# Decayed linear attention with gated output, then top-2 expert feed-forward layer

A Trainium2 kernel in raw Bass, and a series of changes to it. Each change is traced through the code, then its result is given.

Raw engine programs run one layer on 1024 tokens: a first norm, 32 attention heads, an output projection with residual, a second norm, and eight experts with top-2 routing. Each head is a `phase`, in which the tensor engine projects one head while it attends to the previous one in eight chunks; phases 4 to 31 run in hardware loops of two. Operands of the projection, routing and expert matmuls are split into high and low float32r parts, so that `three` forms each such product from three matmuls. Buffers in SBUF and PSUM banks are fixed and reused, and counting semaphores such as `proj_ready`, `kn_ready`, `y_done` and `xl_ready` order every use across engines. After the heads, vector, scalar and tensor walk four groups of two tiles through residual, norm, transpose and split, and then alternate on routing and expert tiles.

## The inputs

The reference program's inputs, by name, type and shape:

~~~text
L0_attn_hidden_states: float32 [1, 1024, 512]
L0_attn_qkv_w: float32 [12288, 512]
L0_attn_out_w: float32 [512, 4096]
L0_attn_gate_w: float32 [4096, 512]
L0_attn_norm_w: float32 [4096]
L0_ffn_W_gate: float32 [512, 8]
L0_ffn_b_gate: float32 [8]
L0_ffn_W_e: float32 [8, 512, 512]
L0_ffn_b_e: float32 [8, 512]
~~~

## The kernel

This version passes the check below.

~~~python
from contextlib import ExitStack
import numpy as np
import concourse.bass as bass
from concourse import mybir
from concourse.alu_op_type import AluOpType as ALU
F32 = mybir.dt.float32
F32R = mybir.dt.float32r
ACT = mybir.ActivationFunctionType
AX_X = mybir.AxisListType.X
P = 128
TOKENS, HID = 1024, 512
HEADS, HD = 32, 128
EXPERTS, TOP_K = 8, 2
EPS = 1e-5
TILES = TOKENS // P
HC = HID // P
HALF = TOKENS // 2
WCOLS = 3 * HD + 2 * HD
V0 = 3 * HD
BANKS = 6
ORDER = [("q", 0), ("k", 0), ("q", 1), ("k", 1), ("g", 0), ("g", 1)]
COL = {"q": 0, "k": HD, "g": 2 * HD}
PIECES = BANKS * HC // TILES
MASK, QD, KD, BD, NW = 0, HD, 2 * HD, 2 * HD + 1, 2 * HD + 2
CCOLS = 2 * HD + 3
KVN = TILES - 1
LAST = HEADS + 2
FIRST = 4
class Phase:
    def __init__(self, base, reg=None):
        self.base, self.reg, self.half = base, reg, base % 2
    def times(self, n, plus=0):
        c = n * self.base + plus
        return c if self.reg is None else self.reg * (2 * n) + c
    def pair(self, n, plus=0):
        c = n * (self.base // 2) + plus
        return c if self.reg is None else self.reg * n + c
    def flags(self):
        if self.reg is not None:
            return True, True, self.half == 1, True
        g = self.base
        return 1 <= g <= HEADS, g < HEADS, self.half == 1 and 3 <= g < HEADS, g >= 2
def need(eng, semaphore, value):
    if not isinstance(value, int) or value > 0:
        eng.wait_ge(semaphore, value)
def layer(nc, x, weights, experts, head_consts, w_gate, b_gate, b_exp, tri, out):
    with ExitStack() as ctx:
        def sb(name, shape, dt=F32):
            return ctx.enter_context(nc.sbuf_tensor(name, shape, dt))
        def psum(name):
            return ctx.enter_context(nc.psum_tensor(name, [P, 512], F32))
        def sem(name):
            return ctx.enter_context(nc.semaphore(name))
        xs = sb("xs", [P, TILES, HID])
        yacc = sb("yacc", [P, TILES, HID])
        xh = sb("xh", [P, HC, TOKENS], F32R)
        xl = sb("xl", [P, HC, TOKENS], F32R)
        raw = [sb(f"raw{j}", [P, HC, WCOLS]) for j in range(2)]
        wh = [sb(f"wh{j}", [P, HC, WCOLS], F32R) for j in range(2)]
        wl = [sb(f"wl{j}", [P, HC, WCOLS], F32R) for j in range(2)]
        qT = [sb(f"qT{j}", [P, TOKENS]) for j in range(2)]
        kT = [sb(f"kT{j}", [P, TOKENS]) for j in range(2)]
        gT = [sb(f"gT{j}", [P, TOKENS]) for j in range(2)]
        qdT = [sb(f"qdT{j}", [P, TOKENS]) for j in range(2)]
        v = sb("v", [P, TILES, 2 * HD])
        cst = [sb(f"cst{j}", [P, CCOLS]) for j in range(2)]
        kn = sb("kn", [P, HD])
        pm = sb("pm", [P, P])
        kv = [sb(f"kv{j}", [P, HD]) for j in range(2)]
        sq = [sb(f"sq{j}", [P, HALF]) for j in range(2)]
        gt = [sb(f"gt{j}", [P, HALF]) for j in range(2)]
        gh = [sb(f"gh{j}", [P, TOKENS], F32R) for j in range(2)]
        gl = [sb(f"gl{j}", [P, TOKENS], F32R) for j in range(2)]
        sqacc = sb("sqacc", [P, TOKENS])
        ident = sb("ident", [P, P])
        ones = sb("ones", [P, 2])
        stats = sb("stats", [P, TILES, 6])
        mv = sb("mv", [P, TILES, 2])
        var = sb("var", [P, TILES])
        root = sb("root", [P, TILES])
        inv = sb("inv", [P, TILES])
        tmp = sb("tmp", [P, TILES])
        rstd = sb("rstd", [P, TILES])
        rs = sb("rs", [P, TILES])
        negm = sb("negm", [P, TILES])
        wgh = sb("wgh", [P, HC, P], F32R)
        wgl = sb("wgl", [P, HC, P], F32R)
        bg = sb("bg", [EXPERTS, 1])
        tri_sb = sb("tri_sb", [P, EXPERTS, EXPERTS])
        lg = sb("lg", [P, TILES // 2, EXPERTS])
        more = sb("more", [P, TILES // 2, EXPERTS, EXPERTS])
        same = sb("same", [P, TILES // 2, EXPERTS, EXPERTS])
        rank = sb("rank", [P, TILES, EXPERTS])
        route = sb("route", [P, EXPERTS, TILES])
        bias = [v[:, 2 * j:2 * j + 2, :].rearrange("p a b -> p (a b)") for j in range(2)]
        z, relu = gt, sq
        wg = qT[0][:, 0:HC * P].rearrange("p (c n) -> p c n", c=HC)
        lgT = qT[1][0:EXPERTS, :]
        ps_proj = [psum(f"ps_proj{j}") for j in range(2)]
        ps_vo = psum("ps_vo")
        ps_t = psum("ps_t")
        ps_s = psum("ps_s")
        ps_kv = psum("ps_kv")
        ps_o = [psum(f"ps_o{j}") for j in range(2)]
        ps_out = [ps_vo, ps_proj[0], ps_proj[1], ps_kv]
        x_in = [sem(f"x_in{t}") for t in range(TILES)]
        raw_in = [sem(f"raw_in{j}") for j in range(2)]
        cst_in = [sem(f"cst_in{j}") for j in range(2)]
        small_in = sem("small_in")
        bias_in = [sem(f"bias_in{j}") for j in range(2)]
        out_sent = sem("out_sent")
        ident_made = sem("ident_made")
        zeroed = sem("zeroed")
        yacc_zeroed = sem("yacc_zeroed")
        var_ready = sem("var_ready")
        root_ready = sem("root_ready")
        xn_ready = sem("xn_ready")
        xt_done = sem("xt_done")
        xh_ready = sem("xh_ready")
        xl_ready = sem("xl_ready")
        w_hi = [sem(f"w_hi{j}") for j in range(2)]
        w_lo = [sem(f"w_lo{j}") for j in range(2)]
        wg_hi = sem("wg_hi")
        wg_lo = sem("wg_lo")
        proj_done = sem("proj_done")
        proj_ready = sem("proj_ready")
        qd_ready = sem("qd_ready")
        v_done = sem("v_done")
        v_ready = sem("v_ready")
        t_done = sem("t_done")
        kn_ready = sem("kn_ready")
        s_done = sem("s_done")
        pm_ready = sem("pm_ready")
        kv_done = sem("kv_done")
        kv_ready = sem("kv_ready")
        o_done = sem("o_done")
        sq_ready = sem("sq_ready")
        sq_added = sem("sq_added")
        gt_ready = sem("gt_ready")
        gh_ready = sem("gh_ready")
        gl_ready = sem("gl_ready")
        y_done = sem("y_done")
        y_added = sem("y_added")
        y_scaled = sem("y_scaled")
        y_based = sem("y_based")
        x2_ready = sem("x2_ready")
        norm_ready = sem("norm_ready")
        rs_ready = sem("rs_ready")
        logit_ready = sem("logit_ready")
        logit_turned = sem("logit_turned")
        rms_done = sem("rms_done")
        logit_done = sem("logit_done")
        routed = sem("routed")
        f_done = sem("f_done")
        z_ready = sem("z_ready")
        relu_ready = sem("relu_ready")
        f_added = sem("f_added")
        step = sem("step")
        block = ctx.enter_context(nc.Block())
        G1 = TILES // 2
        G2 = 2
        GROUPS = TILES // G2
        SPLITS = HC * (LAST // 2)
        def expert_splits(e):
            return SPLITS + HC * (e // 2 + e % 2)
        def loop(engine):
            return nc.Fori(0, (HEADS - FIRST) // 2, engines=[engine], hint_back_edge=True)
        @block.sync
        def _(sp):
            for t in range(G1):
                sp.dma_start(xs[:, t, :], x[t * P:(t + 1) * P, :]).then_inc(x_in[t], 16)
            sp.dma_start(raw[0][:, :, :], weights[0]).then_inc(raw_in[0], 16)
            for t in range(G1, TILES):
                sp.dma_start(xs[:, t, :], x[t * P:(t + 1) * P, :]).then_inc(x_in[t], 16)
            sp.dma_start(raw[1][:, :, :], weights[1]).then_inc(raw_in[1], 16)
            sp.dma_start(bg[:, :], b_gate).then_inc(small_in, 16)
            sp.dma_start(tri_sb[:, :, :], tri).then_inc(small_in, 16)
            def phase(g):
                attend, project, goes_out, before = g.flags()
                j = g.half
                if project:
                    if before:
                        need(sp, gl_ready, g.times(2, -2))
                    sp.dma_start(cst[j][:, :], head_consts[g.times(1)]).then_inc(cst_in[j], 16)
                    need(sp, w_lo[j], g.pair(HC, HC))
                    sp.dma_start(raw[j][:, :, :], weights[g.times(1, 2)]).then_inc(raw_in[j], 16)
            for g in range(FIRST):
                phase(Phase(g))
            with loop(mybir.EngineType.SP) as r:
                phase(Phase(FIRST, r))
                phase(Phase(FIRST + 1, r))
            sp.wait_ge(o_done, 2 * (HEADS - 1))
            sp.dma_start(wg, w_gate).then_inc(small_in, 16)
            sp.wait_ge(o_done, 2 * HEADS)
            sp.dma_start(bias[0], b_exp[0].broadcast_to([P, HID])).then_inc(bias_in[0], 16)
            sp.wait_ge(w_lo[1], SPLITS)
            sp.dma_start(raw[1][:, :, 0:HID], experts[1]).then_inc(raw_in[1], 16)
            for e in range(EXPERTS):
                if e + 1 < EXPERTS:
                    need(sp, z_ready, TILES * e)
                    sp.dma_start(bias[(e + 1) % 2], b_exp[e + 1].broadcast_to([P, HID])).then_inc(bias_in[(e + 1) % 2], 16)
                if e + 2 < EXPERTS:
                    sp.wait_ge(w_lo[e % 2], expert_splits(e))
                    sp.dma_start(raw[e % 2][:, :, 0:HID], experts[e + 2]).then_inc(raw_in[e % 2], 16)
            for t in range(TILES):
                sp.wait_ge(f_added, TILES * (EXPERTS - 1) + t + 1)
                sp.dma_start(out[t * P:(t + 1) * P, :], xs[:, t, :]).then_inc(out_sent, 16)
            sp.wait_ge(out_sent, 16 * TILES)
        @block.gpsimd
        def _(pool):
            nc.gpsimd.memset(ident[:, :], 0.0).then_inc(ident_made, 1)
            pool.wait_ge(ident_made, 1)
            nc.gpsimd.affine_select(out=ident[:, :], in_=ident[:, :], compare_op=ALU.not_equal, fill=1.0,
                                    base=0, pattern=[[-1, P]], channel_multiplier=1).then_inc(ident_made, 1)
            nc.gpsimd.memset(ones[:, :], 1.0).then_inc(zeroed, 1)
            nc.gpsimd.memset(sqacc[:, :], 0.0).then_inc(zeroed, 1)
            for c in range(HC):
                pool.wait_ge(w_hi[0], c + 1)
                nc.gpsimd.tensor_tensor(wl[0][:, c, :], raw[0][:, c, :], wh[0][:, c, :].bitcast(F32),
                                        ALU.subtract).then_inc(w_lo[0], 1)
            pool.wait_ge(zeroed, 2)
            pool.wait_ge(xt_done, TILES)
            nc.gpsimd.memset(yacc[:, :, :], 0.0).then_inc(yacc_zeroed, 1)
            def add_squares(g, head, k):
                pool.wait_ge(sq_ready, g.times(2, 2 * head + k + 1))
                need(pool, sq_added, g.times(2, 2 * head + k))
                cols = slice(k * HALF, (k + 1) * HALF)
                nc.gpsimd.tensor_tensor(sqacc[:, cols], sqacc[:, cols], sq[k][:, :], ALU.add).then_inc(sq_added, 1)
            def phase(g):
                attend, project, goes_out, before = g.flags()
                j = g.half
                if before:
                    add_squares(g, -2, 1)
                if project:
                    pool.wait_ge(cst_in[j], g.pair(16, 16))
                    for k in range(2):
                        pool.wait_ge(proj_ready, g.times(BANKS, 2 * k + 1))
                        cols = slice(k * HALF, (k + 1) * HALF)
                        nc.gpsimd.tensor_tensor(
                            qdT[j][:, cols].rearrange("p (c i) -> p c i", i=P),
                            qT[j][:, cols].rearrange("p (c i) -> p c i", i=P),
                            cst[j][:, QD:QD + P].unsqueeze(1).broadcast_to([P, HALF // P, P]),
                            ALU.mult).then_inc(qd_ready, 1)
                if attend:
                    add_squares(g, -1, 0)
            for g in range(FIRST):
                phase(Phase(g))
            with loop(mybir.EngineType.Pool) as r:
                phase(Phase(FIRST, r))
                phase(Phase(FIRST + 1, r))
            for g in (HEADS, HEADS + 1):
                phase(Phase(g))
            for t in range(TILES):
                pool.wait_ge(y_scaled, t + 1)
                nc.gpsimd.tensor_tensor(xs[:, t, :], xs[:, t, :], yacc[:, t, :], ALU.add).then_inc(y_based, 1)
            for n in range(EXPERTS * TILES):
                t = n % TILES
                pool.wait_ge(relu_ready, n + 1)
                if n >= TILES:
                    pool.wait_ge(f_added, n - TILES + 1)
                else:
                    pool.wait_ge(xn_ready, TILES + t + 1)
                nc.gpsimd.tensor_tensor(xs[:, t, :], xs[:, t, :], relu[n % 2][:, :], ALU.add).then_inc(f_added, 1)
        @block.scalar
        def _(act):
            def roots(cols, count):
                act.wait_ge(var_ready, count)
                nc.scalar.activation(root[:, cols], var[:, cols], ACT.Sqrt).then_inc(root_ready, 1)
            def x_hi(n):
                t = n % TILES
                act.wait_ge(xt_done, n + 1)
                nc.scalar.activation(xh[:, :, t * P:(t + 1) * P],
                                     ps_o[n % 2][:, :].rearrange("p (c i) -> p c i", i=P),
                                     ACT.Copy).then_inc(xh_ready, 1)
            def w_hi_chunk(j, c, cols=WCOLS):
                nc.scalar.activation(wh[j][:, c, 0:cols], raw[j][:, c, 0:cols], ACT.Copy).then_inc(w_hi[j], 1)
            def phase(g):
                attend, project, goes_out, before = g.flags()
                j = g.half
                prev = 1 - j
                def squares(head, k):
                    act.wait_ge(o_done, g.times(2, 2 * head + k + 1))
                    need(act, sq_added, g.times(2, 2 * head + k - 1))
                    nc.scalar.activation(sq[k][:, :], ps_o[k][:, :], ACT.Square).then_inc(sq_ready, 1)
                def gated_hi(head, k):
                    m = (j + head) % 2
                    act.wait_ge(gt_ready, g.times(2, 2 * head + k + 1))
                    nc.scalar.activation(gh[m][:, k * HALF:(k + 1) * HALF], gt[k][:, :], ACT.Copy,
                                         scale=cst[m][:, NW:NW + 1]).then_inc(gh_ready, 1)
                for s in range(TILES):
                    if attend:
                        if s == 0:
                            act.wait_ge(cst_in[prev], g.pair(16, 16 * j))
                        act.wait_ge(t_done, g.times(TILES, s + 1 - TILES))
                        nc.scalar.activation(kn[:, :], ps_t[:, 0:HD], ACT.Copy,
                                             scale=cst[prev][:, KD:KD + 1]).then_inc(kn_ready, 1)
                    if project and j == 0 and s >= 1:
                        act.wait_ge(v_done, g.pair(TILES, s))
                        nc.scalar.activation(v[:, s - 1, :], ps_vo[:, 0:2 * HD], ACT.Silu).then_inc(v_ready, 1)
                    if g.reg is None and g.base == 0 and s == 2:
                        for t in range(G1, TILES):
                            x_hi(t)
                    if before and s == 0:
                        squares(-2, 1)
                    if before and s == 1:
                        if j == 0:
                            need(act, y_done, g.pair(TILES, -TILES))
                        gated_hi(-2, 1)
                    if attend and s == 4:
                        squares(-1, 0)
                    if attend and s == 5:
                        if goes_out:
                            act.wait_ge(y_done, g.pair(TILES, 4 - TILES))
                        gated_hi(-1, 0)
                    if project:
                        for b, (what, th) in enumerate(ORDER):
                            if (HC * b + HC - 1) // PIECES != s:
                                continue
                            act.wait_ge(proj_done, g.times(BANKS, b + 1))
                            if what == "g" and before:
                                act.wait_ge(gt_ready, g.times(2, -2))
                            dst = {"q": qT, "k": kT, "g": gT}[what][j][:, th * HALF:(th + 1) * HALF]
                            src = ps_proj[b % 2][:, :]
                            if what == "g":
                                nc.scalar.activation(dst, src, ACT.Tanh, scale=0.5).then_inc(proj_ready, 1)
                            else:
                                nc.scalar.activation(dst, src, ACT.Silu).then_inc(proj_ready, 1)
                    if s % 2 == 0 and g.times(1) is not None and (g.reg is not None or g.base + 1 < LAST):
                        if s == 0:
                            act.wait_ge(raw_in[prev], g.pair(16, 16 + 16 * j))
                            if j == 1:
                                act.wait_ge(v_done, g.pair(TILES, TILES))
                            elif before:
                                act.wait_ge(proj_done, g.times(BANKS))
                                need(act, y_done, g.pair(TILES, -TILES))
                        w_hi_chunk(prev, s // 2)
                if project and j == 0:
                    act.wait_ge(v_done, g.pair(TILES, TILES))
                    nc.scalar.activation(v[:, TILES - 1, :], ps_vo[:, 0:2 * HD], ACT.Silu).then_inc(v_ready, 1)
            roots(slice(0, G1), 1)
            act.wait_ge(raw_in[0], 16)
            for c in range(HC):
                w_hi_chunk(0, c)
                x_hi(c)
            roots(slice(G1, TILES), 2)
            for g in range(FIRST):
                phase(Phase(g))
            with loop(mybir.EngineType.Activation) as r:
                phase(Phase(FIRST, r))
                phase(Phase(FIRST + 1, r))
            for g in (HEADS, HEADS + 1):
                phase(Phase(g))
            roots(slice(0, TILES), 3)
            act.wait_ge(small_in, 3 * 16)
            nc.scalar.activation(wgh[:, :, :], wg, ACT.Copy).then_inc(wg_hi, 1)
            act.wait_ge(rs_ready, 1)
            def scale_y(t):
                nc.scalar.activation(yacc[:, t, :], yacc[:, t, :], ACT.Copy,
                                     scale=rs[:, t:t + 1]).then_inc(y_scaled, 1)
            def x2_norm(m):
                roots(slice(m * G2, (m + 1) * G2), 4 + m)
                act.wait_ge(norm_ready, m + 1)
                for t in range(m * G2, (m + 1) * G2):
                    nc.scalar.activation(yacc[:, t, :], xs[:, t, :], ACT.Identity, bias=negm[:, t:t + 1],
                                         scale=rstd[:, t:t + 1]).then_inc(xn_ready, 1)
            def logits(k):
                act.wait_ge(logit_done, k + 1)
                nc.scalar.activation(lgT[:, k * HALF:(k + 1) * HALF], ps_s[0:EXPERTS, :], ACT.Identity,
                                     bias=bg[:, :]).then_inc(logit_ready, 1)
            def weigh(e, t):
                n = TILES * e + t
                if e == 0 and t % (TILES // 2) == 0:
                    act.wait_ge(routed, 2 * t // TILES + 1)
                act.wait_ge(z_ready, n + 1)
                if n >= 2:
                    act.wait_ge(f_added, n - 1)
                nc.scalar.activation(relu[n % 2][:, :], z[n % 2][:, :], ACT.Relu,
                                     scale=route[:, e, t:t + 1]).then_inc(relu_ready, 1)
            def w_hi_expert(e, c):
                j = e % 2
                if c == 0:
                    act.wait_ge(raw_in[j], 16 * (LAST // 2 + e // 2 + e % 2))
                    if e >= 2:
                        act.wait_ge(f_done, TILES * (e - 1))
                    else:
                        act.wait_ge(y_done, TILES * HEADS // 2)
                w_hi_chunk(j, c, HID)
            for t in range(3):
                scale_y(t)
            for m in range(GROUPS):
                for t in range(2 * m + 3, min(2 * m + 5, TILES)):
                    scale_y(t)
                x2_norm(m)
                for t in range(m * G2, (m + 1) * G2):
                    x_hi(TILES + t)
                if m == 2:
                    logits(0)
                if m >= 2:
                    w_hi_expert(1, m - 2)
            for t in range(TILES):
                if t in (1, 3):
                    w_hi_expert(1, 2 + t // 2)
                if t == TILES // 2:
                    logits(1)
                weigh(0, t)
            for e in range(1, EXPERTS):
                for t in range(TILES):
                    if t % 2 == 0 and e + 1 < EXPERTS:
                        w_hi_expert(e + 1, t // 2)
                    weigh(e, t)
        @block.vector
        def _(dve):
            links = [0]
            def link(ins):
                links[0] += 1
                ins.then_inc(step, 1)
                dve.wait_ge(step, links[0])
            def inverse_root(cols, count, dst):
                dve.wait_ge(root_ready, count)
                link(nc.vector.reciprocal(inv[:, cols], root[:, cols]))
                link(nc.vector.tensor_tensor(tmp[:, cols], inv[:, cols], inv[:, cols], ALU.mult))
                link(nc.vector.tensor_tensor(tmp[:, cols], tmp[:, cols], var[:, cols], ALU.mult))
                link(nc.vector.tensor_scalar(tmp[:, cols], tmp[:, cols], -0.5, 1.5, ALU.mult, ALU.add))
                link(nc.vector.tensor_tensor(dst[:, cols], inv[:, cols], tmp[:, cols], ALU.mult))
            def norm_stats(t):
                link(nc.vector.bn_stats(stats[:, t, :], xs[:, t, :]))
                link(nc.vector.bn_aggr(mv[:, t, :], stats[:, t, :]))
            def variances(cols):
                nc.vector.tensor_scalar(var[:, cols], mv[:, cols, 1], EPS, None, ALU.add).then_inc(var_ready, 1)
            def normalise(cols, count):
                inverse_root(cols, count, rstd)
                for t in range(cols.start, cols.stop):
                    nc.vector.tensor_scalar(yacc[:, t, :], xs[:, t, :], mv[:, t, 0:1], rstd[:, t:t + 1],
                                            ALU.subtract, ALU.mult).then_inc(xn_ready, 1)
            def x_lo(n):
                t = n % TILES
                dve.wait_ge(xh_ready, n + 1)
                cols = slice(t * P, (t + 1) * P)
                nc.vector.tensor_tensor(xl[:, :, cols], ps_o[n % 2][:, :].rearrange("p (c i) -> p c i", i=P),
                                        xh[:, :, cols].bitcast(F32), ALU.subtract).then_inc(xl_ready, 1)
            def w_lo_chunk(j, c, count, cols=WCOLS):
                dve.wait_ge(w_hi[j], count)
                nc.vector.tensor_tensor(wl[j][:, c, 0:cols], raw[j][:, c, 0:cols],
                                        wh[j][:, c, 0:cols].bitcast(F32), ALU.subtract).then_inc(w_lo[j], 1)
            def phase(g):
                attend, project, goes_out, before = g.flags()
                j = g.half
                prev = 1 - j
                def gated(head, k):
                    m = (j + head) % 2
                    dve.wait_ge(sq_ready, g.times(2, 2 * head + k + 1))
                    dve.wait_ge(proj_ready, g.times(BANKS, BANKS * head + 5 + k))
                    nc.vector.scalar_tensor_tensor(gt[k][:, :], gT[m][:, k * HALF:(k + 1) * HALF], 1.0,
                                                   ps_o[k][:, :], ALU.add, ALU.mult).then_inc(gt_ready, 1)
                def gated_lo(head, k):
                    m = (j + head) % 2
                    cols = slice(k * HALF, (k + 1) * HALF)
                    dve.wait_ge(gh_ready, g.times(2, 2 * head + k + 1))
                    nc.vector.scalar_tensor_tensor(gl[m][:, cols], gt[k][:, :], cst[m][:, NW:NW + 1],
                                                   gh[m][:, cols].bitcast(F32),
                                                   ALU.mult, ALU.subtract).then_inc(gl_ready, 1)
                def add_y(t):
                    if g.reg is None and g.base == 3 and t == 0:
                        dve.wait_ge(yacc_zeroed, 1)
                    dve.wait_ge(y_done, g.pair(TILES, t + 1 - TILES))
                    nc.vector.tensor_tensor(yacc[:, t, :], yacc[:, t, :], ps_vo[:, :], ALU.add).then_inc(y_added, 1)
                for s in range(TILES):
                    if attend:
                        if s == 0:
                            dve.wait_ge(cst_in[prev], g.pair(16, 16 * j))
                        dve.wait_ge(s_done, g.times(TILES, s + 1 - TILES))
                        nc.vector.tensor_tensor(pm[:, :], ps_s[:, 0:P], cst[prev][:, MASK:MASK + P],
                                                ALU.mult).then_inc(pm_ready, 1)
                    if goes_out and s >= 1:
                        add_y(s - 1)
                    if before and s == 0:
                        gated(-2, 1)
                    if attend and s == 4:
                        gated(-1, 0)
                    if before and s == 1:
                        gated_lo(-2, 1)
                    if attend and s == 5:
                        gated_lo(-1, 0)
                    if attend and s < KVN:
                        dve.wait_ge(kv_done, g.times(KVN, s + 1 - KVN))
                        if s == 0:
                            nc.vector.tensor_copy(kv[1][:, :], ps_kv[:, 0:HD]).then_inc(kv_ready, 1)
                        else:
                            dve.wait_ge(kv_ready, g.times(KVN, s - KVN))
                            nc.vector.scalar_tensor_tensor(kv[(s + 1) % 2][:, :], kv[s % 2][:, :],
                                                           cst[prev][:, BD:BD + 1], ps_kv[:, 0:HD],
                                                           ALU.mult, ALU.add).then_inc(kv_ready, 1)
                    if s % 2 == 1 and (g.reg is not None or g.base + 1 < LAST):
                        c = s // 2
                        w_lo_chunk(prev, c, g.pair(HC, c + 1 + HC * j))
                if goes_out:
                    add_y(TILES - 1)
            first, second = slice(0, G1), slice(G1, TILES)
            for t in range(G1):
                dve.wait_ge(x_in[t], 16)
                norm_stats(t)
            variances(first)
            normalise(first, 1)
            for t in range(G1):
                dve.wait_ge(x_in[G1 + t], 16)
                norm_stats(G1 + t)
                x_lo(t)
            variances(second)
            normalise(second, 2)
            for t in range(G1, TILES):
                x_lo(t)
            for g in range(FIRST):
                phase(Phase(g))
            with loop(mybir.EngineType.DVE) as r:
                phase(Phase(FIRST, r))
                phase(Phase(FIRST + 1, r))
            for g in (HEADS, HEADS + 1):
                phase(Phase(g))
            dve.wait_ge(rms_done, 1)
            nc.vector.tensor_scalar(var[:, :], ps_t[:, 0:2 * TILES:2], 1.0 / (HEADS * HD), EPS,
                                    ALU.mult, ALU.add).then_inc(var_ready, 1)
            inverse_root(slice(0, TILES), 3, rs)
            nc.vector.tensor_scalar(rs[:, :], rs[:, :], 0.5, None, ALU.mult).then_inc(rs_ready, 1)
            dve.wait_ge(rs_ready, 1)
            dve.wait_ge(wg_hi, 1)
            nc.vector.tensor_tensor(wgl[:, :, :], wg, wgh[:, :, :].bitcast(F32), ALU.subtract).then_inc(wg_lo, 1)
            def x2(t):
                dve.wait_ge(y_done, TILES * (HEADS // 2 - 1) + t + 1)
                dve.wait_ge(y_based, t + 1)
                nc.vector.scalar_tensor_tensor(xs[:, t, :], ps_out[t % 4][:, :], rs[:, t:t + 1], xs[:, t, :],
                                               ALU.mult, ALU.add).then_inc(x2_ready, 1)
                dve.wait_ge(x2_ready, t + 1)
            def choose(k):
                n = TILES // 2
                grid = [P, n, EXPERTS, EXPERTS]
                dve.wait_ge(logit_turned, k + 1)
                link(nc.vector.tensor_copy(lg[:, :, :].rearrange("p t e -> p (t e)"), ps_t[:, 0:n * EXPERTS]))
                other = lg[:, :, :].unsqueeze(2).broadcast_to(grid)
                own = lg[:, :, :].unsqueeze(3).broadcast_to(grid)
                link(nc.vector.tensor_tensor(more[:, :, :, :], other, own, ALU.is_gt))
                link(nc.vector.tensor_tensor(same[:, :, :, :], other, own, ALU.is_equal))
                link(nc.vector.tensor_tensor(same[:, :, :, :], same[:, :, :, :],
                                             tri_sb[:, :, :].unsqueeze(1).broadcast_to(grid), ALU.mult))
                link(nc.vector.tensor_tensor(more[:, :, :, :], more[:, :, :, :], same[:, :, :, :], ALU.add))
                link(nc.vector.tensor_reduce(rank[:, k * n:(k + 1) * n, :], more[:, :, :, :], AX_X, ALU.add))
                nc.vector.tensor_scalar(route[:, :, k * n:(k + 1) * n].rearrange("p e t -> p t e"),
                                        rank[:, k * n:(k + 1) * n, :], TOP_K - 0.5, 1.0 / TOP_K,
                                        ALU.is_lt, ALU.mult).then_inc(routed, 1)
            def add_bias(e, t):
                n = TILES * e + t
                if t == 0:
                    dve.wait_ge(bias_in[e % 2], 16 * (e // 2 + 1))
                dve.wait_ge(f_done, n + 1)
                if n >= 2:
                    dve.wait_ge(relu_ready, n - 1)
                nc.vector.tensor_tensor(z[n % 2][:, :], ps_out[n % 4][:, :], bias[e % 2],
                                        ALU.add).then_inc(z_ready, 1)
            def w_lo_expert(e, c):
                w_lo_chunk(e % 2, c, expert_splits(e) - HC + c + 1, HID)
            for m in range(GROUPS):
                cols = slice(m * G2, (m + 1) * G2)
                for t in range(cols.start, cols.stop):
                    x2(t)
                    norm_stats(t)
                variances(cols)
                if m >= 1:
                    for t in range(cols.start - G2, cols.start):
                        x_lo(TILES + t)
                inverse_root(cols, 4 + m, rstd)
                nc.vector.scalar_tensor_tensor(negm[:, cols], mv[:, cols, 0], -1.0, rstd[:, cols],
                                               ALU.mult, ALU.mult).then_inc(norm_ready, 1)
                if m == 2:
                    add_bias(0, 0)
                if m >= 2:
                    w_lo_expert(1, m - 2)
            choose(0)
            for t in range(TILES - G2, TILES):
                x_lo(TILES + t)
            for t in range(1, 5):
                add_bias(0, t)
                if t in (2, 4):
                    w_lo_expert(1, 1 + t // 2)
            choose(1)
            for t in range(5, TILES):
                add_bias(0, t)
            for e in range(1, EXPERTS):
                for t in range(TILES):
                    if t % 2 == 1 and e + 1 < EXPERTS:
                        w_lo_expert(e + 1, t // 2)
                    add_bias(e, t)
        @block.tensor
        def _(pe):
            def three(ps, stat, mov, first, last):
                nc.tensor.matmul(ps, stat[0], mov[1], start=first, stop=False)
                nc.tensor.matmul(ps, stat[0], mov[0], start=False, stop=False)
                return nc.tensor.matmul(ps, stat[1], mov[0], start=False, stop=last)
            def transpose_x(n):
                t = n % TILES
                pe.wait_ge(xn_ready, n + 1)
                if n >= 2:
                    pe.wait_ge(xl_ready, n - 1)
                for c in range(HC):
                    last = nc.tensor.transpose(ps_o[n % 2][:, c * P:(c + 1) * P],
                                               yacc[:, t, c * P:(c + 1) * P], ident[:, :])
                last.then_inc(xt_done, 1)
            def phase(g):
                attend, project, goes_out, before = g.flags()
                j = g.half
                prev = 1 - j
                for s in range(TILES):
                    tile = slice(s * P, (s + 1) * P)
                    if g.reg is None and g.base == 0 and s == 2:
                        for t in range(G1, TILES):
                            transpose_x(t)
                    if attend:
                        if s % 4 == 0:
                            pe.wait_ge(proj_ready, g.times(BANKS, s // 2 + 2 - BANKS))
                        need(pe, kn_ready, g.times(TILES, s - TILES))
                        nc.tensor.transpose(ps_t[:, 0:HD], kT[prev][:, tile], ident[:, :]).then_inc(t_done, 1)
                        need(pe, pm_ready, g.times(TILES, s - TILES))
                        nc.tensor.matmul(ps_s[:, 0:P], kT[prev][:, tile], qT[prev][:, tile],
                                         start=True, stop=True).then_inc(s_done, 1)
                    if project:
                        for n in range(PIECES * s, PIECES * (s + 1)):
                            b, c = n // HC, n % HC
                            what, th = ORDER[b]
                            if g.reg is None and g.base == 0 and c == 0 and b in (0, 2):
                                pe.wait_ge(xl_ready, G1 if b == 0 else TILES)
                            if b == 0:
                                pe.wait_ge(w_lo[j], g.pair(HC, c + 1))
                            if c == 0:
                                need(pe, proj_ready, g.times(BANKS, b - 1))
                            w = slice(COL[what], COL[what] + HD)
                            x0 = slice(th * HALF, (th + 1) * HALF)
                            last = three(ps_proj[b % 2][:, :], (wh[j][:, c, w], wl[j][:, c, w]),
                                         (xh[:, c, x0], xl[:, c, x0]), c == 0, c == HC - 1)
                            if c == HC - 1:
                                last.then_inc(proj_done, 1)
                    if attend:
                        vs = v[:, s, prev * HD:(prev + 1) * HD]
                        if s < KVN:
                            pe.wait_ge(kn_ready, g.times(TILES, s + 1 - TILES))
                            need(pe, kv_ready, g.times(KVN, s - KVN))
                            if s == 1 and j == 1:
                                pe.wait_ge(v_ready, g.pair(TILES, TILES))
                            nc.tensor.matmul(ps_kv[:, 0:HD], kn[:, :], vs, start=True, stop=True).then_inc(kv_done, 1)
                        o = ps_o[s // 4][:, (s % 4) * P:(s % 4 + 1) * P]
                        if s % 4 == 0:
                            need(pe, gt_ready, g.times(2, s // 4 - 3))
                        pe.wait_ge(pm_ready, g.times(TILES, s + 1 - TILES))
                        last = nc.tensor.matmul(o, vs, pm[:, :], start=True, stop=s == 0)
                        if s:
                            pe.wait_ge(kv_ready, g.times(KVN, s - KVN))
                            if s in (1, 4):
                                pe.wait_ge(qd_ready, g.times(2, s // 4 - 1))
                            last = nc.tensor.matmul(o, kv[s % 2][:, :], qdT[prev][:, tile], start=False, stop=True)
                        if s % 4 == 3:
                            last.then_inc(o_done, 1)
                    if project and j == 0:
                        if s == 0:
                            pe.wait_ge(w_lo[0], g.pair(HC, HC))
                            need(pe, y_added, g.pair(TILES, -TILES))
                        else:
                            pe.wait_ge(v_ready, g.pair(TILES, s))
                        for c in range(HC):
                            w = slice(V0, V0 + 2 * HD)
                            last = three(ps_vo[:, 0:2 * HD], (xh[:, c, tile], xl[:, c, tile]),
                                         (wh[0][:, c, w], wl[0][:, c, w]), c == 0, c == HC - 1)
                        last.then_inc(v_done, 1)
                    if goes_out:
                        if s == 0:
                            pe.wait_ge(w_lo[1], g.pair(HC, HC))
                            if project:
                                pe.wait_ge(v_ready, g.pair(TILES, TILES))
                        else:
                            pe.wait_ge(y_added, g.pair(TILES, s - TILES))
                        if s % 4 == 0:
                            pe.wait_ge(gl_ready, g.times(2, s // 4 - 3))
                        for m in range(2):
                            w = slice(V0, V0 + 2 * HD)
                            last = three(ps_vo[:, :].rearrange("p (a b) -> p a b", a=2),
                                         (gh[m][:, tile], gl[m][:, tile]),
                                         (wh[1][:, 2 * m:2 * m + 2, w], wl[1][:, 2 * m:2 * m + 2, w]),
                                         m == 0, m == 1)
                        last.then_inc(y_done, 1)
            pe.wait_ge(ident_made, 2)
            for t in range(G1):
                transpose_x(t)
            for g in range(FIRST):
                phase(Phase(g))
            with loop(mybir.EngineType.PE) as r:
                phase(Phase(FIRST, r))
                phase(Phase(FIRST + 1, r))
            phase(Phase(HEADS))
            def out_tile(t):
                if t == 0:
                    pe.wait_ge(w_lo[1], SPLITS)
                    pe.wait_ge(kv_ready, KVN * HEADS)
                if t % 4 == 0:
                    pe.wait_ge(gl_ready, 2 * HEADS - 1 + t // 4)
                if t >= 4:
                    pe.wait_ge(x2_ready, t - 3)
                tile = slice(t * P, (t + 1) * P)
                w = slice(V0, V0 + 2 * HD)
                for m in range(2):
                    last = three(ps_out[t % 4][:, :].rearrange("p (a b) -> p a b", a=2),
                                 (gh[m][:, tile], gl[m][:, tile]),
                                 (wh[1][:, 2 * m:2 * m + 2, w], wl[1][:, 2 * m:2 * m + 2, w]), m == 0, m == 1)
                last.then_inc(y_done, 1)
            for t in range(2):
                out_tile(t)
            pe.wait_ge(sq_added, 2 * HEADS)
            pe.wait_ge(zeroed, 2)
            pe.wait_ge(kn_ready, HEADS * TILES)
            for t in range(TILES):
                last = nc.tensor.matmul(ps_t[:, 2 * t:2 * t + 2], sqacc[:, t * P:(t + 1) * P], ones[:, :],
                                        start=True, stop=True)
            last.then_inc(rms_done, 1)
            for t in range(2, TILES):
                out_tile(t)
            def expert_tile(e, t):
                n = TILES * e + t
                if t == 0:
                    pe.wait_ge(w_lo[e % 2], expert_splits(e))
                if e == 0:
                    pe.wait_ge(xl_ready, TILES + t + 1)
                if n < 4:
                    pe.wait_ge(x2_ready, TILES - 3 + n)
                else:
                    pe.wait_ge(z_ready, n - 3)
                for c in range(HC):
                    tile = slice(t * P, (t + 1) * P)
                    last = three(ps_out[n % 4][:, :], (xh[:, c, tile], xl[:, c, tile]),
                                 (wh[e % 2][:, c, 0:HID], wl[e % 2][:, c, 0:HID]), c == 0, c == HC - 1)
                last.then_inc(f_done, 1)
            def logits(k):
                if k == 0:
                    pe.wait_ge(wg_lo, 1)
                    pe.wait_ge(pm_ready, HEADS * TILES)
                pe.wait_ge(xl_ready, TILES + (k + 1) * TILES // 2)
                if k:
                    pe.wait_ge(logit_ready, k)
                half = slice(k * HALF, (k + 1) * HALF)
                for c in range(HC):
                    last = three(ps_s[:, :], (wgh[:, c, :], wgl[:, c, :]), (xh[:, c, half], xl[:, c, half]),
                                 c == 0, c == HC - 1)
                last.then_inc(logit_done, 1)
            def turn_logits(k):
                pe.wait_ge(logit_ready, k + 1)
                if k:
                    pe.wait_ge(routed, k)
                for m in range(TILES // 2):
                    last = nc.tensor.transpose(ps_t[:, EXPERTS * m:EXPERTS * (m + 1)],
                                               lgT[:, k * HALF + m * P:k * HALF + (m + 1) * P],
                                               ident[0:EXPERTS, 0:EXPERTS])
                last.then_inc(logit_turned, 1)
            for t in range(3):
                transpose_x(TILES + t)
            expert_tile(0, 0)
            transpose_x(TILES + 3)
            expert_tile(0, 1)
            for t in (4, 5):
                transpose_x(TILES + t)
            logits(0)
            expert_tile(0, 2)
            turn_logits(0)
            transpose_x(TILES + 6)
            expert_tile(0, 3)
            transpose_x(TILES + 7)
            for t in (4, 5):
                expert_tile(0, t)
            logits(1)
            expert_tile(0, 6)
            turn_logits(1)
            expert_tile(0, 7)
            for e in range(1, EXPERTS):
                for t in range(TILES):
                    expert_tile(e, t)
def head_constants():
    layer_idx, n_layers = 1, 32
    base = 1.0 / 2.0 ** (8.0 / HEADS)
    factor = 1.0 - layer_idx / (n_layers - 1 + 1e-05) + 1e-05
    slope = (base ** (np.arange(HEADS) + 1.0) * factor)[:, None, None]
    r = np.arange(P) + 1.0
    diff = r[None, :] - r[:, None]
    mask = np.where(diff >= 0, np.exp(-slope * np.maximum(diff, 0)), 0.0)
    qd = np.broadcast_to(np.exp(-slope * r), (HEADS, P, P))
    kd = np.exp(-slope * (P - r)[:, None])
    bd = np.broadcast_to(np.exp(-slope * P), (HEADS, P, 1))
    return np.concatenate([mask, qd, kd, bd], axis=2).astype(np.float32)
def kernel(**inputs):
    import concourse.bacc as bacc
    from concourse.bass_utils import run_bass_kernel_spmd
    a = {k.split("_", 1)[1]: np.asarray(val) for k, val in inputs.items()}
    x = np.ascontiguousarray(a["attn_hidden_states"]).reshape(TOKENS, HID)
    def transposed(w):
        return w.T.reshape(HC, P, -1).transpose(1, 0, 2)
    qkv = a["attn_qkv_w"].reshape(HEADS, 3, HD, HID)
    gate = a["attn_gate_w"].reshape(HEADS, HD, HID)
    out_w = a["attn_out_w"]
    weights = np.zeros((LAST, P, HC, WCOLS), np.float32)
    for g in range(LAST):
        if g < HEADS:
            weights[g, :, :, 0:HD] = transposed(qkv[g, 0])
            weights[g, :, :, HD:2 * HD] = transposed(qkv[g, 1])
            weights[g, :, :, 2 * HD:3 * HD] = transposed(gate[g])
            if g % 2 == 0:
                weights[g, :, :, V0:V0 + HD] = transposed(qkv[g, 2])
                weights[g, :, :, V0 + HD:V0 + 2 * HD] = transposed(qkv[g + 1, 2])
        if g % 2 == 1 and g >= 3:
            for m in range(2):
                h = g - 3 + m
                w = out_w[:, h * HD:(h + 1) * HD].T
                weights[g, :, 2 * m:2 * m + 2, V0:V0 + 2 * HD] = w.reshape(HD, 2, 2 * HD)
    experts = a["ffn_W_e"].reshape(EXPERTS, HC, P, HID).transpose(0, 2, 1, 3)
    weights[HEADS, :, :, 0:HID] = experts[0]
    w_gate = np.zeros((P, HC, P), np.float32)
    w_gate[:, :, 0:EXPERTS] = a["ffn_W_gate"].reshape(HC, P, EXPERTS).transpose(1, 0, 2)
    norm_w = a["attn_norm_w"].reshape(HEADS, HD, 1)
    consts = np.concatenate([head_constants(), norm_w], axis=2)
    tri = np.broadcast_to(np.tril(np.ones((EXPERTS, EXPERTS), np.float32), -1), (P, EXPERTS, EXPERTS))
    arrays = {
        "x": x, "weights": weights, "experts": experts, "head_consts": consts,
        "w_gate": w_gate, "b_gate": a["ffn_b_gate"].reshape(EXPERTS, 1),
        "b_exp": a["ffn_b_e"].reshape(EXPERTS, 1, HID),
        "tri": tri,
    }
    arrays = {k: np.ascontiguousarray(val) for k, val in arrays.items()}
    nc = bacc.Bacc("TRN2", target_bir_lowering=False, num_devices=1)
    aps = [nc.dram_tensor(k, val.shape, F32, kind="ExternalInput").ap() for k, val in arrays.items()]
    out = nc.dram_tensor("out", (TOKENS, HID), F32, kind="ExternalOutput").ap()
    layer(nc, *aps, out)
    r = run_bass_kernel_spmd(nc, [arrays], core_ids=[0])
    return r.results[0]["out"].reshape(1, TOKENS, HID)
~~~

## The check

Each version is built for the chip and then run in the instruction-level simulator with its race detector on. The run must end, and the outputs must be finite and agree with the reference within bounds. A version can fail by a data race (a PSUM bank conflict among them), a semaphore race, a deadlock, NaN or inf, wrong values, a read of memory that it has not written, or a refusal by the build. The simulator fills memory that was never written with NaN and refuses most reads of bytes that still belong to an earlier tile.

## Change 1, to the kernel above

~~~diff
--- before.py
+++ after.py
@@ -571,8 +571,7 @@
                                                ALU.mult, ALU.mult).then_inc(norm_ready, 1)
                 if m == 2:
                     add_bias(0, 0)
-                if m >= 2:
-                    w_lo_expert(1, m - 2)
+                w_lo_expert(1, m)
             choose(0)
             for t in range(TILES - G2, TILES):
                 x_lo(TILES + t)
~~~

The change makes the vector engine call `w_lo_expert(1, m)` in every pass of its four-group loop, where it called `w_lo_expert(1, m - 2)` in the last two. Two things are to be checked: whether scalar can post each `w_hi[1]` count awaited there without first needing a later `norm_ready`, and whether `w_lo[1]` rises once per chunk, so that `expert_splits` still names finished chunks.

`w_lo_expert(e, c)` waits for `expert_splits(e) - HC + c + 1`. `SPLITS` is 68 and `expert_splits(1)` is 72, so in pass 0 vector waits for `w_hi[1]` at 69, with `x2_ready` at 2 and `norm_ready` at 1. Scalar raises 69 in its own pass 2, through `w_hi_expert(1, m - 2)`. In pass 0 scalar stands in `x_hi(TILES + t)` for `xt_done` 9. The tensor engine issues that transpose behind `for t in range(2, TILES):`, where `out_tile(6)` runs `pe.wait_ge(x2_ready, t - 3)` for 3. The third `x2_ready` comes from `x2(2)` in vector's pass 1, behind the wait for 69. Vector waits for scalar, scalar for tensor, tensor for vector.

As for `w_lo[1]`, the loop now splits chunks 0 to 3, and `w_lo_expert(1, 1 + t // 2)` still repeats 2 and 3. The count would reach 74 in place of 72, so expert 3's wait for 76 would pass two chunks early. That second fault lies in calls behind pass 0, where vector has already stopped for good.

Verdict: it deadlocks.

Result: the version deadlocked.

~~~text
DeadlockException: Deadlock detected!
simulate(): machine quiescent with 45 timeline(s) still parked — deadlock:
  core 0 I-1000: parked on DeviceAcquire { device: Engine { engine: Activation, component: WAIT_STAGE }, role: OTHER, parts: DeviceParts { mask: 65535, mode: 0 } }
  core 0 I-1002: parked on DeviceAcquire { device: Engine { engine: Activation, component: WAIT_STAGE }, role: OTHER, parts: DeviceParts { mask: 65535, mode: 0 } }
  core 0 I-1004: parked on DeviceAcquire { device: Engine { engine: Activation, component: WAIT_STAGE }, role: OTHER, parts: DeviceParts { mask: 65535, mode: 0 } }
  core 0 I-1005: parked on DeviceAcquire { device: Engine { engine: Activation, component: WAIT_STAGE }, role: OTHER, parts: DeviceParts { mask: 65535, mode: 0 } }
[cut]
~~~

## Change 2, to the kernel above

~~~diff
--- before.py
+++ after.py
@@ -160,6 +160,7 @@
         G1 = TILES // 2
         G2 = 2
         GROUPS = TILES // G2
+        SCALED = 3
         SPLITS = HC * (LAST // 2)
         def expert_splits(e):
             return SPLITS + HC * (e // 2 + e % 2)
@@ -251,7 +252,13 @@
             for g in (HEADS, HEADS + 1):
                 phase(Phase(g))
             for t in range(TILES):
-                pool.wait_ge(y_scaled, t + 1)
+                if t < SCALED:
+                    pool.wait_ge(y_scaled, t + 1)
+                else:
+                    pool.wait_ge(rs_ready, 1)
+                    nc.gpsimd.tensor_scalar(yacc[:, t, :], yacc[:, t, :], rs[:, t:t + 1], None,
+                                            ALU.mult).then_inc(y_scaled, 1)
+                    pool.wait_ge(y_scaled, t + 1)
                 nc.gpsimd.tensor_tensor(xs[:, t, :], xs[:, t, :], yacc[:, t, :], ALU.add).then_inc(y_based, 1)
             for n in range(EXPERTS * TILES):
                 t = n % TILES
@@ -385,11 +392,9 @@
                     else:
                         act.wait_ge(y_done, TILES * HEADS // 2)
                 w_hi_chunk(j, c, HID)
-            for t in range(3):
+            for t in range(SCALED):
                 scale_y(t)
             for m in range(GROUPS):
-                for t in range(2 * m + 3, min(2 * m + 5, TILES)):
-                    scale_y(t)
                 x2_norm(m)
                 for t in range(m * G2, (m + 1) * G2):
                     x_hi(TILES + t)
@@ -569,18 +574,16 @@
                 inverse_root(cols, 4 + m, rstd)
                 nc.vector.scalar_tensor_tensor(negm[:, cols], mv[:, cols, 0], -1.0, rstd[:, cols],
                                                ALU.mult, ALU.mult).then_inc(norm_ready, 1)
-                if m == 2:
-                    add_bias(0, 0)
-                if m >= 2:
-                    w_lo_expert(1, m - 2)
-            choose(0)
             for t in range(TILES - G2, TILES):
                 x_lo(TILES + t)
-            for t in range(1, 5):
+            add_bias(0, 0)
+            add_bias(0, 1)
+            choose(0)
+            for t in range(2, 5):
                 add_bias(0, t)
-                if t in (2, 4):
-                    w_lo_expert(1, 1 + t // 2)
+                w_lo_expert(1, t - 2)
             choose(1)
+            w_lo_expert(1, HC - 1)
             for t in range(5, TILES):
                 add_bias(0, t)
             for e in range(1, EXPERTS):
@@ -754,20 +757,18 @@
                                                lgT[:, k * HALF + m * P:k * HALF + (m + 1) * P],
                                                ident[0:EXPERTS, 0:EXPERTS])
                 last.then_inc(logit_turned, 1)
-            for t in range(3):
+            for t in range(4):
                 transpose_x(TILES + t)
             expert_tile(0, 0)
-            transpose_x(TILES + 3)
+            transpose_x(TILES + 4)
             expert_tile(0, 1)
-            for t in (4, 5):
-                transpose_x(TILES + t)
+            transpose_x(TILES + 5)
             logits(0)
+            transpose_x(TILES + 6)
             expert_tile(0, 2)
+            transpose_x(TILES + 7)
             turn_logits(0)
-            transpose_x(TILES + 6)
-            expert_tile(0, 3)
-            transpose_x(TILES + 7)
-            for t in (4, 5):
+            for t in (3, 4, 5):
                 expert_tile(0, t)
             logits(1)
             expert_tile(0, 6)
~~~

The change moves the scaling of `yacc` tiles 3 to 7 from scalar to gpsimd and reorders the routing and first-expert work on vector and tensor. Two things are to be checked: whether each `y_scaled` count, now raised by two engines, names the tile its waiter reads, and whether the reordered waits on `xl_ready`, `logit_turned`, `relu_ready` and `w_hi[1]` can all be met without a cycle.

For tiles 0 to 2 gpsimd waits for `y_scaled` 1 to 3. Its own first increment stands at tile 3, behind the wait for 3, so those counts are scalar's three `scale_y` calls. Scalar has no further call, so counts 4 to 8 are gpsimd's, and `pool.wait_ge(y_scaled, t + 1)` separates each multiply from its add. `rs_ready` precedes the read of `rs`. Beyond those three calls, scalar overwrites a `yacc` tile only after `norm_ready`, which vector raises after `y_based`. Each count names its tile.

Transposes 8 to 15 need `xl_ready` 7 to 14, the last six raised in vector's passes 1 to 3, which no longer contain a wait on `f_done` or `w_hi[1]`. `turn_logits(0)` follows transpose 15 and needs `logit_ready` 1 from scalar's pass 2. `add_bias(0, 0)` and `add_bias(0, 1)` need no `relu_ready`; after `choose(0)`, `weigh(0, 0)` to `weigh(0, 2)` supply 1 to 3 for tiles 2 to 4. `w_hi[1]` 69 and 70 come in passes 2 and 3, 71 and 72 before `weigh(0, 1)` and `weigh(0, 3)`. Scalar's `logits(1)` stands behind `weigh(0, 3)` and so needs `z_ready` 4, raised before `choose(1)`. All waits are met.

Verdict: it passes the check.

Result: the version passed the check.

## Change 3, on top of change 2

~~~diff
--- before.py
+++ after.py
@@ -64,8 +64,8 @@
         qdT = [sb(f"qdT{j}", [P, TOKENS]) for j in range(2)]
         v = sb("v", [P, TILES, 2 * HD])
         cst = [sb(f"cst{j}", [P, CCOLS]) for j in range(2)]
-        kn = sb("kn", [P, HD])
-        pm = sb("pm", [P, P])
+        kn_sb = sb("kn", [P, HD])
+        pm_sb = sb("pm", [P, P])
         kv = [sb(f"kv{j}", [P, HD]) for j in range(2)]
         sq = [sb(f"sq{j}", [P, HALF]) for j in range(2)]
         gt = [sb(f"gt{j}", [P, HALF]) for j in range(2)]
@@ -164,6 +164,9 @@
         SPLITS = HC * (LAST // 2)
         def expert_splits(e):
             return SPLITS + HC * (e // 2 + e % 2)
+        def chunk_buffers(project):
+            own = (ps_t, ps_s, kn_sb, pm_sb)
+            return [own] if project else [own, (ps_proj[0], ps_proj[1], kT[0][:, 0:HD], kT[0][:, HD:HD + P])]
         def loop(engine):
             return nc.Fori(0, (HEADS - FIRST) // 2, engines=[engine], hint_back_edge=True)
         @block.sync
@@ -299,7 +302,9 @@
                         if s == 0:
                             act.wait_ge(cst_in[prev], g.pair(16, 16 * j))
                         act.wait_ge(t_done, g.times(TILES, s + 1 - TILES))
-                        nc.scalar.activation(kn[:, :], ps_t[:, 0:HD], ACT.Copy,
+                        turns = chunk_buffers(project)
+                        pst, _, kn, _ = turns[s % len(turns)]
+                        nc.scalar.activation(kn[:, :], pst[:, 0:HD], ACT.Copy,
                                              scale=cst[prev][:, KD:KD + 1]).then_inc(kn_ready, 1)
                     if project and j == 0 and s >= 1:
                         act.wait_ge(v_done, g.pair(TILES, s))
@@ -347,8 +352,10 @@
             roots(slice(0, G1), 1)
             act.wait_ge(raw_in[0], 16)
             for c in range(HC):
-                w_hi_chunk(0, c)
                 x_hi(c)
+                if c != 1:
+                    w_hi_chunk(0, max(c - 1, 0))
+            w_hi_chunk(0, HC - 1)
             roots(slice(G1, TILES), 2)
             for g in range(FIRST):
                 phase(Phase(g))
@@ -398,13 +405,10 @@
                 x2_norm(m)
                 for t in range(m * G2, (m + 1) * G2):
                     x_hi(TILES + t)
-                if m == 2:
-                    logits(0)
-                if m >= 2:
-                    w_hi_expert(1, m - 2)
+            logits(0)
             for t in range(TILES):
-                if t in (1, 3):
-                    w_hi_expert(1, 2 + t // 2)
+                if t in (1, 2, 3, 5):
+                    w_hi_expert(1, {1: 0, 2: 1, 3: 2, 5: 3}[t])
                 if t == TILES // 2:
                     logits(1)
                 weigh(0, t)
@@ -474,7 +478,9 @@
                         if s == 0:
                             dve.wait_ge(cst_in[prev], g.pair(16, 16 * j))
                         dve.wait_ge(s_done, g.times(TILES, s + 1 - TILES))
-                        nc.vector.tensor_tensor(pm[:, :], ps_s[:, 0:P], cst[prev][:, MASK:MASK + P],
+                        turns = chunk_buffers(project)
+                        _, pss, _, pm = turns[s % len(turns)]
+                        nc.vector.tensor_tensor(pm[:, :], pss[:, 0:P], cst[prev][:, MASK:MASK + P],
                                                 ALU.mult).then_inc(pm_ready, 1)
                     if goes_out and s >= 1:
                         add_y(s - 1)
@@ -610,19 +616,33 @@
                 attend, project, goes_out, before = g.flags()
                 j = g.half
                 prev = 1 - j
+                turns = chunk_buffers(project)
+                def scores(s):
+                    pst, pss = turns[s % len(turns)][0:2]
+                    if s == 1 and not project:
+                        pe.wait_ge(proj_ready, BANKS * HEADS)
+                    cols = slice(s * P, (s + 1) * P)
+                    used = max(s + 1 - len(turns), 0) - TILES
+                    need(pe, kn_ready, g.times(TILES, used))
+                    nc.tensor.transpose(pst[:, 0:HD], kT[prev][:, cols], ident[:, :]).then_inc(t_done, 1)
+                    need(pe, pm_ready, g.times(TILES, used))
+                    nc.tensor.matmul(pss[:, 0:P], kT[prev][:, cols], qT[prev][:, cols],
+                                     start=True, stop=True).then_inc(s_done, 1)
                 for s in range(TILES):
                     tile = slice(s * P, (s + 1) * P)
+                    kn, pm = turns[s % len(turns)][2:4]
                     if g.reg is None and g.base == 0 and s == 2:
                         for t in range(G1, TILES):
                             transpose_x(t)
                     if attend:
                         if s % 4 == 0:
                             pe.wait_ge(proj_ready, g.times(BANKS, s // 2 + 2 - BANKS))
-                        need(pe, kn_ready, g.times(TILES, s - TILES))
-                        nc.tensor.transpose(ps_t[:, 0:HD], kT[prev][:, tile], ident[:, :]).then_inc(t_done, 1)
-                        need(pe, pm_ready, g.times(TILES, s - TILES))
-                        nc.tensor.matmul(ps_s[:, 0:P], kT[prev][:, tile], qT[prev][:, tile],
-                                         start=True, stop=True).then_inc(s_done, 1)
+                        if project:
+                            scores(s)
+                        else:
+                            for ahead in ((0, 1) if s == 0 else (s + 1,)):
+                                if ahead < TILES:
+                                    scores(ahead)
                     if project:
                         for n in range(PIECES * s, PIECES * (s + 1)):
                             b, c = n // HC, n % HC
@@ -699,6 +719,8 @@
                 if t == 0:
                     pe.wait_ge(w_lo[1], SPLITS)
                     pe.wait_ge(kv_ready, KVN * HEADS)
+                    pe.wait_ge(kn_ready, TILES * HEADS)
+                    pe.wait_ge(pm_ready, TILES * HEADS)
                 if t % 4 == 0:
                     pe.wait_ge(gl_ready, 2 * HEADS - 1 + t // 4)
                 if t >= 4:
@@ -719,7 +741,7 @@
                 last = nc.tensor.matmul(ps_t[:, 2 * t:2 * t + 2], sqacc[:, t * P:(t + 1) * P], ones[:, :],
                                         start=True, stop=True)
             last.then_inc(rms_done, 1)
-            for t in range(2, TILES):
+            for t in range(2, TILES - 1):
                 out_tile(t)
             def expert_tile(e, t):
                 n = TILES * e + t
@@ -757,7 +779,10 @@
                                                lgT[:, k * HALF + m * P:k * HALF + (m + 1) * P],
                                                ident[0:EXPERTS, 0:EXPERTS])
                 last.then_inc(logit_turned, 1)
-            for t in range(4):
+            for t in range(2):
+                transpose_x(TILES + t)
+            out_tile(TILES - 1)
+            for t in range(2, 4):
                 transpose_x(TILES + t)
             expert_tile(0, 0)
             transpose_x(TILES + 4)
~~~

The change alternates two sets of chunk buffers in the last attention phase, borrowing `ps_proj` and `kT[0]`, and reorders start-up splits, `logits(0)` and `out_tile(TILES - 1)`. Two things are to be checked: whether every earlier access to a borrowed buffer finishes before its reuse, and whether `out_tile(TILES - 1)`, `logits(0)` and the moved `w_hi_expert` calls leave no cycle among the engines' waits.

In phase 32, `scores(1)` waits for `BANKS * HEADS`, 192, which is scalar's last projection read of both `ps_proj` banks. Phase 31's matmuls read `kT[0]`; scalar and vector write it after `t_done` and `s_done` reach 250, raised behind those matmuls. The Trainium skill, "TensorE: Matmul & The Clock Gate", says MATMULs complete in program order. For s of 1 or more, `scores(s)` waits for 247 + s `kn_ready` and `pm_ready`, which covers chunk s - 2 of its set, and stands behind the matmuls reading that chunk's `kn` and `pm`. `out_tile(0)` waits for 256 of both. Every reuse is ordered.

At start-up `x_hi(c)` needs transposes only, and chunks 0 to 3 keep their order. `out_tile(TILES - 1)` needs `x2_ready` 4, raised before vector's `x_lo(TILES)`. Scalar's `logits(0)` follows `x_hi(15)`, and transpose 15 precedes `turn_logits(0)`. `w_hi[1]` 69, 70 and 71 need `z_ready` 1, 2 and 3; vector awaits them after raising 3, 4 and 5. Count 72 needs `weigh(0, 4)`, hence `routed` 2, and vector awaits it after `choose(1)`. The waits form no cycle.

Verdict: it passes the check.

Result: the version passed the check.

## Change 4, to the kernel above

~~~diff
--- before.py
+++ after.py
@@ -716,7 +716,7 @@
                 last = nc.tensor.matmul(ps_t[:, 2 * t:2 * t + 2], sqacc[:, t * P:(t + 1) * P], ones[:, :],
                                         start=True, stop=True)
             last.then_inc(rms_done, 1)
-            for t in range(2, TILES):
+            for t in range(2, TILES - 1):
                 out_tile(t)
             def expert_tile(e, t):
                 n = TILES * e + t
@@ -754,20 +754,21 @@
                                                lgT[:, k * HALF + m * P:k * HALF + (m + 1) * P],
                                                ident[0:EXPERTS, 0:EXPERTS])
                 last.then_inc(logit_turned, 1)
-            for t in range(3):
+            for t in range(2):
+                transpose_x(TILES + t)
+            out_tile(TILES - 1)
+            for t in range(2, 4):
                 transpose_x(TILES + t)
             expert_tile(0, 0)
-            transpose_x(TILES + 3)
+            transpose_x(TILES + 4)
             expert_tile(0, 1)
-            for t in (4, 5):
-                transpose_x(TILES + t)
+            transpose_x(TILES + 5)
             logits(0)
+            transpose_x(TILES + 6)
             expert_tile(0, 2)
+            transpose_x(TILES + 7)
             turn_logits(0)
-            transpose_x(TILES + 6)
-            expert_tile(0, 3)
-            transpose_x(TILES + 7)
-            for t in (4, 5):
+            for t in (3, 4, 5):
                 expert_tile(0, t)
             logits(1)
             expert_tile(0, 6)
~~~

The change issues `out_tile(TILES - 1)` after the first two second-norm transposes and moves later transposes ahead of `expert_tile(0, 2)`, `turn_logits(0)` and `expert_tile(0, 3)`. Two things are to be checked: whether scalar and vector can post the `xn_ready` and `xl_ready` counts of the moved transposes without work queued behind them, and whether waiters on the last `y_done` can hold until the later `out_tile(TILES - 1)`.

`transpose_x(n)` needs `xn_ready` n + 1 and `xl_ready` n - 1. For n = 11 these are 12 and 10, from pass 1 of scalar and vector, before vector's first `f_done` wait. For 12 and 13 vector raises `xl_ready` 12 and `norm_ready` 3 in pass 2 before `add_bias(0, 0)`, and `expert_tile(0, 0)` already stands ahead. Vector then waits for `w_hi[1]` 69, which scalar raises after `x_hi(13)` and `logits(0)`; transpose 13 and the tensor engine's `logits(0)` precede transpose 14. In pass 3 vector raises `xl_ready` 14 and `norm_ready` 4 before waiting for 70, so transposes 14 and 15 proceed. `expert_tile(0, 2)` between them needs `x2_ready` 7, from the same pass. `choose(0)` comes later still.

`y_done` 128 is awaited by `x2(7)` in vector's pass 3 and by `act.wait_ge(y_done, TILES * HEADS // 2)` in scalar's pass 2. `out_tile(TILES - 1)` needs `x2_ready` 4 from vector's pass 1, and the two transposes ahead of it need scalar's pass 0. It therefore runs before either waiter needs it, and counts 121 to 128 still name tiles 0 to 7.

Verdict: it passes the check.

Result: the version passed the check.

## Change 5, on top of change 3

~~~diff
--- before.py
+++ after.py
@@ -719,8 +719,6 @@
                 if t == 0:
                     pe.wait_ge(w_lo[1], SPLITS)
                     pe.wait_ge(kv_ready, KVN * HEADS)
-                    pe.wait_ge(kn_ready, TILES * HEADS)
-                    pe.wait_ge(pm_ready, TILES * HEADS)
                 if t % 4 == 0:
                     pe.wait_ge(gl_ready, 2 * HEADS - 1 + t // 4)
                 if t >= 4:
~~~

The change removes the waits for the final `kn_ready` and `pm_ready` counts from the start of `out_tile(0)`. Two things are to be checked: whether the remaining waits order scalar's last `kn` read of `ps_proj[0]` before `out_tile(1)` writes that bank, and whether they order vector's last `pm` read of `ps_proj[1]` before `out_tile(2)` writes that one.

In phase `HEADS`, chunk 7 uses set 7 % 2 = 1, so scalar's last `kn` copy reads `ps_proj[0]` and raises `kn_ready` to 256. The tensor engine's `kv` matmuls run for `s < KVN` and wait for at most 255; `scores(7)` waits for 254. In `out_tile(0)`, `w_lo[1]` at 68 covers scalar's split in step 6, one step before that copy; `kv_ready` at 224 covers chunk 6; `gl_ready` at 63 covers step 5. `out_tile(1)` adds no wait, and `pe.wait_ge(kn_ready, HEADS * TILES)` stands behind it. Its writes to `ps_out[1]`, which is `ps_proj[0]`, can begin while scalar's step 7 still reads the bank.

For `ps_proj[1]`, chunk 7's output matmul runs `pe.wait_ge(pm_ready, g.times(TILES, s + 1 - TILES))`, which is 256, ahead of every `out_tile`. Vector's last read is ordered.

The Trainium skill, "PSUM — Partial Sum Buffer", says that a TensorE write and a ScalarE read in one bank and quadrant at once raise a collision error. The unordered pair on `ps_proj[0]` is the fault.

Verdict: it fails with a data race.

Result: the version failed with a data race.

~~~text
PsumBankConflict: PSUM bank conflict (core 0): PE WRITE(ps_proj0) and the earlier Activation READ(ps_proj0) both use PSUM bank 0, partitions 0-31, and nothing orders them: the earlier instruction is Activation instruction #848 and engine PE is only synchronized with Activation instructions through #847. Two engines may not access one 2048-byte PSUM bank within the same 32-partition quadrant at the same time, reads included and whether or not their bytes overlap (here partitions 0-127 on Activation and 0-127 on PE): the bank is one single-ported RAM per partition and the hardware does not arbitrate. On trn2 the NEFF runs to completion and NRT reports TRAINIUM_NC_ERROR_TYPE_PSUM_COLLISION (NRT_EXEC_COMPLETED_WITH_ERR, code 1004), a colliding read can return corrupted data and a colliding Activation or DVE write is mostly dropped; measured for every pairing of a PE write, an Activation read or write and a DVE read or write in one block, clean across quadrants and across banks. Order the two with a semaphore wait, or put them on different banks. (neuron-cc's scheduler fences such pairs, in a pass concourse does not run; Tile serializes the accesses to each PSUM bank.)
[cut]
~~~

## Change 6, to the kernel above

~~~diff
--- before.py
+++ after.py
@@ -707,7 +707,7 @@
                                  (gh[m][:, tile], gl[m][:, tile]),
                                  (wh[1][:, 2 * m:2 * m + 2, w], wl[1][:, 2 * m:2 * m + 2, w]), m == 0, m == 1)
                 last.then_inc(y_done, 1)
-            for t in range(2):
+            for t in range(3):
                 out_tile(t)
             pe.wait_ge(sq_added, 2 * HEADS)
             pe.wait_ge(zeroed, 2)
~~~

The change extends the first `out_tile` loop from two tiles to three, ahead of the matmuls that sum `sqacc` into `ps_t`. Two things are to be checked: whether each `y_done` count that `x2` waits for stands for the tile it then reads, and whether every write of `out_tile(2)` to `ps_proj[1]` is ordered against the reads of that bank by scalar and vector.

The first loop now issues tiles 0, 1 and 2, and `for t in range(2, TILES):` issues tile 2 again. `y_done` becomes 121, 122 and 123 for the first three, 124 for the repeated tile 2, and 125 for tile 3. `x2(t)` waits for `TILES * (HEADS // 2 - 1) + t + 1`, or 121 + t. Count 123 stands for the first writing of tile 2 only, and `x2(3)` accepts 124, the repeat.

Scalar's projection reads of `ps_proj[1]` end in phase 31, ahead of the `kn_ready` counts from 249 on that the tensor engine awaits in phase 32. Vector's `x2(2)` reads `ps_out[2]`, the same bank, after `y_done` 123 and `y_based` 3; the latter follows `rs_ready` and so `rms_done`. The six matmuls of the repeat stand behind the one that raises `rms_done`, and `out_tile` waits on `x2_ready` only from `t >= 4`. Read and rewrite are unordered, and the Trainium skill, "PSUM — Partial Sum Buffer", calls that a collision. `x2(3)`, which could read `ps_kv` before tile 3 is written, is a second fault behind `x2(2)` in vector's queue.

Verdict: it fails with a data race.

Result: the version failed with a data race.

~~~text
PsumBankConflict: PSUM bank conflict (core 0): DVE READ(ps_proj1) and the earlier PE WRITE(ps_proj1) both use PSUM bank 1, partitions 0-31, and nothing orders them: the earlier instruction is PE instruction #5840 and engine DVE is only synchronized with PE instructions through #5834. Two engines may not access one 2048-byte PSUM bank within the same 32-partition quadrant at the same time, reads included and whether or not their bytes overlap (here partitions 0-127 on PE and 0-127 on DVE): the bank is one single-ported RAM per partition and the hardware does not arbitrate. On trn2 the NEFF runs to completion and NRT reports TRAINIUM_NC_ERROR_TYPE_PSUM_COLLISION (NRT_EXEC_COMPLETED_WITH_ERR, code 1004), a colliding read can return corrupted data and a colliding Activation or DVE write is mostly dropped; measured for every pairing of a PE write, an Activation read or write and a DVE read or write in one block, clean across quadrants and across banks. Order the two with a semaphore wait, or put them on different banks. (neuron-cc's scheduler fences such pairs, in a pass concourse does not run; Tile serializes the accesses to each PSUM bank.)
[cut]
~~~

## Change 7, on top of change 2

~~~diff
--- before.py
+++ after.py
@@ -392,19 +392,18 @@
                     else:
                         act.wait_ge(y_done, TILES * HEADS // 2)
                 w_hi_chunk(j, c, HID)
-            for t in range(SCALED):
+            for t in range(3):
                 scale_y(t)
             for m in range(GROUPS):
+                for t in range(2 * m + 3, min(2 * m + 5, TILES)):
+                    scale_y(t)
                 x2_norm(m)
                 for t in range(m * G2, (m + 1) * G2):
                     x_hi(TILES + t)
-                if m == 2:
-                    logits(0)
-                if m >= 2:
-                    w_hi_expert(1, m - 2)
+            logits(0)
             for t in range(TILES):
-                if t in (1, 3):
-                    w_hi_expert(1, 2 + t // 2)
+                if t in (1, 2, 3, 5):
+                    w_hi_expert(1, {1: 0, 2: 1, 3: 2, 5: 3}[t])
                 if t == TILES // 2:
                     logits(1)
                 weigh(0, t)
~~~

The change has scalar call `scale_y` inside its group loop for tiles 3 to 7, and moves `logits(0)` and the `w_hi_expert(1, ...)` calls after that loop. Two things are to be checked: whether each `yacc` tile is multiplied by `rs` exactly once, with `y_scaled` counting it, before gpsimd adds it to `xs`, and whether the moved calls still satisfy vector's `logit_turned` and `w_hi[1]` waits.

Scalar runs `scale_y` for tiles 0 to 2, then 3 and 4 in pass 0, 5 and 6 in pass 1, and 7 in pass 2. In gpsimd the branch `if t < SCALED:` with `SCALED = 3` still sends tiles 3 to 7 to its own multiply by `rs`. At tile 3 gpsimd has awaited `y_scaled` 3, for tile 2, and `rs_ready` 1. Scalar's `scale_y(3)` raises count 4 when it completes, and gpsimd awaits 4 only after its multiply. Gpsimd therefore reads `yacc[:, t, :]` while scalar can still be writing that tile. A second fault lies in the value: five tiles are scaled twice and `y_scaled` would reach 13. The unordered read comes first, at the first tile both engines scale.

For the moved calls, transpose 15 precedes `turn_logits(0)`, so scalar reaches `logits(0)` and `choose(0)` gets `logit_turned` 1. `w_hi[1]` 69 to 71 need `z_ready` 1 to 3, which vector raises before awaiting them; 72 follows `weigh(0, 4)`, whose `routed` 2 comes from `choose(1)`, ahead of vector's wait. That place holds, and the race on `yacc` remains.

Verdict: it fails with a data race.

Result: the version failed with a data race.

~~~text
RaceCondition: Single-core race (core 0)
READ(yacc) without proper synchronization with prior op WRITE(yacc) which is Activation instruction #856, but this READ is only synchronized with Activation instructions through #855.
Prior Instruction I-993 : ACT Activation out=[dt.float32@yacc_set+1536:[[4096, 128], [1, 512]]] in=[dt.float32@yacc_set+1536:[[4096, 128], [1, 512]], 0, dt.float32@rs_set+3:[[8, 128], [1, 1]], 0] func=ActivationFunctionType.Copy  update:S[y_scaled]++1
[cut]
~~~
